# A change to a kernel

A Trainium2 kernel in raw Bass. Each change is traced through the code before it is run; then its result is given, and at the end why.

## The inputs

From the reference program:

~~~python
kernel_name = 'mk_adj_preln_d2_adj_r2_26a72e'
_drawn_inputs = setup_inputs
def setup_inputs(seed: int=0):
    np.random.seed(seed)
    _w = jnp.asarray
    def _rec_inputs():
        import jax
        import jax.numpy as jnp
        _gk = jax.random.key(seed)
        x = -0.000929 + 1 * jax.random.normal(jax.random.fold_in(_gk, 1), (8192, 128), jnp.float32)
        _a = jax.random.bernoulli(jax.random.fold_in(_gk, 2), 0.00195312, (8192, 8192))
        _a = jnp.logical_or(_a, jnp.swapaxes(_a, -1, -2))
        _a = jnp.logical_or(_a, jnp.eye(8192, dtype=bool))
        adj = _a.astype(jnp.int32)
        return (x, adj)
    x, adj = _rec_inputs()
    def _L0_gnn_setup():
        import jax, jax.numpy as jnp
        import numpy as np
        N = 4096
        IN = 128
        OUT = 128
        THR = 0.0001
        ALPHA = 0.2
        NEG = -1000000000.0
        key = jax.random.key(seed)
        k1, k2, k3, k4 = jax.random.split(key, 4)
        inp = jax.random.normal(k1, (N, IN), jnp.float32)
        W = jax.random.normal(k2, (IN, OUT), jnp.float32) * (1.414 * np.sqrt(2.0 / (IN + OUT)))
        a = jax.random.normal(k3, (2 * OUT, 1), jnp.float32) * (1.414 * np.sqrt(2.0 / (2 * OUT + 1)))
        adj = jax.random.randint(k4, (N, N), 0, 2, jnp.int32)
        return {'input': inp, 'W': W, 'a': a, 'adj': adj, 'M': N}
    _L0_gnn_all = _L0_gnn_setup()
    _L0_gnn_in = {k: v for k, v in _L0_gnn_all.items() if k in ('W', 'a')}
    del _L0_gnn_all
    def _L1_gnn_setup():
        import jax, jax.numpy as jnp
        import numpy as np
        ALPHA = 0.2
        NEG_INF = -9000000000000000.0
        key = jax.random.key(seed)
        k1, k2, k3, k4 = jax.random.split(key, 4)
        N, F_IN, F_OUT = (4096, 128, 128)
        h = jax.random.normal(k1, (N, F_IN), dtype=jnp.float32)
        adj = jax.random.randint(k2, (N, N), 0, 2, dtype=jnp.int32)
        W = jax.random.normal(k3, (F_IN, F_OUT), dtype=jnp.float32) * (1.414 / np.sqrt(F_IN))
        a = jax.random.normal(k4, (2 * F_OUT, 1), dtype=jnp.float32) * (1.414 / np.sqrt(2 * F_OUT))
        return {'h': h, 'adj': adj, 'W': W, 'a': a}
    _L1_gnn_all = _L1_gnn_setup()
    _L1_gnn_in = {k: v for k, v in _L1_gnn_all.items() if k in ('W', 'a')}
    del _L1_gnn_all
    return {'x': x, 'adj': adj, 'L0_gnn_W': _L0_gnn_in['W'], 'L0_gnn_a': _L0_gnn_in['a'], 'L1_gnn_W': _L1_gnn_in['W'], 'L1_gnn_a': _L1_gnn_in['a']}
def setup_inputs(seed=0):
    import zlib
    import numpy as np
    out = dict(_drawn_inputs(seed))
    spreads = {}
    factors = {'L1_gnn_a': 8.0}
    for name, (base, spread) in spreads.items():
        noise = np.random.default_rng([zlib.crc32(name.encode()), seed]).standard_normal(out[name].shape)
        drawn = base * np.exp(spread * noise) if base else spread * noise
        out[name] = jnp.asarray(drawn.astype(out[name].dtype))
    for name, factor in factors.items():
        out[name] = (out[name] * factor).astype(out[name].dtype)
    return out
~~~

## The kernel

This version passes the check below. Parts that the changes do not touch are left out, as marked.

~~~python
from contextlib import ExitStack
import concourse.bass as bass
from concourse import mybir
ALU = mybir.AluOpType
ACT = mybir.ActivationFunctionType
AX = mybir.AxisListType
F32 = mybir.dt.float32
BF16 = mybir.dt.bfloat16
U8 = mybir.dt.uint8
U16 = mybir.dt.uint16
I32 = mybir.dt.int32
N = 8192
F = 128
P = 128
T = N // P
FZ = F + 1
ALPHA = 0.2
THR = 1e-4
EPS = 1e-5
CH = 2048
NC = N // CH
SLOTS = 2
BP = P // 4
ADJS = 3
ACCS = 3
UJ = 8
U = T // UJ
UC = U // NC
Q = 16
QT = T // Q
QN = QT * P
XP = 4
UN = 6
LEAD = 4
LOOPS = (T - LEAD) // UN
G = 8
GW = G * P
NG = T // G
BK = 4
HALVES = 2
COLS = 2
LC = N // BK // COLS
CT = T // COLS
SBT = 8
SUBS = CT // SBT
NSUB = T // SBT
PIECES = HALVES * BK * BK
NA = 6
ER = 5
RING = 4
FOLDS = 8
CB = CH // P
STEEP = 200.0
FAST_SPREAD = 85.0
SHIFT = 30.0
MARGIN = 0.01
SMALL = 1e-30
NEVER = 1e30
def kernel_program(nc, x, adj, W0, a0, W1, a1, out):
    ctx = ExitStack()
    def sb(name, shape, dt=F32):
        return ctx.enter_context(nc.sbuf_tensor(name, shape, dt))
    def ps(name, cols):
        return ctx.enter_context(nc.psum_tensor(name, [P, cols], F32))
    sems = {}
    def sem(name):
        if name not in sems:
            sems[name] = ctx.enter_context(nc.semaphore(name))
        return sems[name]
    with ctx:
        arena = sb("arena", [P, 5 * N])
        def part(start, size):
            return arena[:, start:start + size]
        d_row = part(0, N)
        r_row = part(N, N)
        row2 = r_row
        weights = [part((2 + i) * N, N) for i in range(SLOTS)]
        adj_buf = [part(4 * N + i * CH, CH).bitcast(I32) for i in range(ADJS)]
        wT = [part(4 * N + ADJS * CH + i * UJ * P, UJ * P) for i in range(2)]
        h_all = sb("h_all", [P, T, FZ])
        half_step = sb("half_step", [P, 1])
        ident = sb("ident", [P, P])
        ones = sb("ones", [P, P])
        a_three = sb("a_three", [P, 3])
        rows_of = sb("rows_of", [P, BK, P])
        cnt = [sb(f"cnt{i}", [P, BK, G, COLS]) for i in range(2)]
        quarter_counts = sb("quarter_counts", [P, BK, G])
        inv = sb("inv", [P, G])
        fl = sb("fl", [P, G])
        mean_row = sb("mean_row", [P, F])
        sd_col = sb("sd_col", [P, T, 3])
        D_col = sb("D_col", [P, T])
        rho_col = sb("rho_col", [P, T])
        r_col = sb("r_col", [P, T])
        low_exp = sb("low_exp", [P, 2])
        at_risk = sb("at_risk", [P, T])
        path = sb("path", [P, 2], I32)
        path_f = sb("path_f", [P, 2])
        lin = sb("lin", [P, T])
        top = sb("top", [P, 1])
        low = sb("low", [P, 1])
        base = sb("base", [P, 1])
        exp_bias = sb("exp_bias", [P, 2])
        flag = sb("flag", [P, 3])
        edges_kept = sb("edges_kept", [P, 1])
        z_part = sb("z_part", [P, SLOTS, NC])
        cnt_part = sb("cnt_part", [P, SLOTS, NC])
        v_part = sb("v_part", [P, NC])
        v_top = sb("v_top", [P, 4])
        neg_m = sb("neg_m", [P, SLOTS])
        z_sum = sb("z_sum", [P, UN])
        n_edges = sb("n_edges", [P, UN])
        theta = sb("theta", [P, UN])
        scale = sb("scale", [P, UN])
        empty = sb("empty", [P, UN])
        x_res = sb("x_res", [P, ACCS, F])
        h_res = sb("h_res", [P, ACCS, F])
        y = sb("y", [P, F])
        y_exp = sb("y_exp", [P, F])
        rest = sb("rest", [P, F])
        x_out = sb("x_out", [P, ACCS, F])
        psum = ps("psum", 8 * 512)
        def bank(i, banks=1):
            return psum[:, i * 512:(i + banks) * 512]
        turn = [bank(0, 2), bank(2, 2)]
        acc = [bank(4 + i) for i in range(ACCS)]
        spare = bank(7)
        x_mid = nc.dram_tensor("x_mid", [N, F], F32, kind="Internal").ap()
        h_mid = nc.dram_tensor("h_mid", [N, F], F32, kind="Internal").ap()
        r_mid = nc.dram_tensor("r_mid", [1, N], F32, kind="Internal").ap()
        d_mid = nc.dram_tensor("d_mid", [1, N], F32, kind="Internal").ap()
        edgesT = nc.dram_tensor("edgesT", [NG * NSUB, P, SBT * GW], U8, kind="Internal").ap()
        packs = [part(h * CT * P, CT * P) for h in range(HALVES)]
        pack_bytes = [w.bitcast(U8).rearrange("p (a w k) -> p k a w", a=BK, k=BK) for w in packs]
        pack_words = [w.rearrange("p (a m j) -> p m a j", a=BK, j=BP) for w in packs]
        edges = part(2 * N, ER * SBT * GW // 4)
        edge_words = edges.rearrange("p (s b h i) -> p s h b i", s=ER, b=SBT, h=HALVES)
        edge_bytes = edges.bitcast(U8).rearrange("p (s b n k) -> p s b k n", s=ER, b=SBT, k=BK)
        edge_blocks = edges.bitcast(U8).rearrange("p (s w) -> p s w", s=ER)
        adj_in = [part(4 * N - (NA - i) * LC, LC).bitcast(I32) for i in range(NA)]
        assert 2 * N + ER * SBT * GW // 4 <= 4 * N - NA * LC
        adj_in_loaded = [sem(f"adj_in_loaded{i}") for i in range(NA)]
        masked = sem("masked")
        turned = sem("edges_turned")
        edges_stored = [sem(f"edges_stored{i}") for i in range(ER)]
        adj_pieces = adj.rearrange("(a t i) (b c n) -> t a c b i n", a=BK, i=BP, b=BK, c=COLS)
        def rows_in(ap):
            return ap.rearrange("(b t j) f -> b j t f", b=BK, j=BP)
        def each_quarter():
            return [(b, slice(b * BP, (b + 1) * BP)) for b in range(BK)]
        def piece(n):
            g, r = n // (COLS * PIECES), n % (COLS * PIECES)
            c, r = r // PIECES, r % PIECES
            h, k, a = r // (BK * BK), r // BK % BK, r % BK
            return g, c, h, k, a
        def load_piece(pool, n):
            g, c, h, k, a = piece(n)
            if n >= NA:
                pool.wait_ge(masked, n - NA + 1)
            pool.dma_start(adj_in[n % NA], adj_pieces[g * G + 2 * k + h, a, c])\
                .then_inc(adj_in_loaded[n % NA], 16)
        def mask_piece(act, n):
            g, c, h, k, a = piece(n)
            act.wait_ge(adj_in_loaded[n % NA], 16 * (n // NA + 1))
            if n >= PIECES and k == 0 and a == 0:
                act.wait_ge(turned, turn_number(n // PIECES - 1, h, SUBS - 1))
            nc.scalar.activation(pack_bytes[h][:, k, a], adj_in[n % NA],
                                 ACT.Sigmoid, bias=half_step[:, 0:1], scale=STEEP,
                                 accum_out=cnt[g % 2][:, a, 2 * k + h, c:c + 1]).then_inc(masked, 1)
        def turn_number(chunk, h, s):
            return chunk * HALVES * SUBS + h * SUBS + s + 1
        def turn_edges(dve, chunk, h, s):
            block = chunk * SUBS + s
            if s == 0:
                dve.wait_ge(masked, chunk * PIECES + (h + 1) * BK * BK)
            if block >= ER and h == 0:
                dve.wait_ge(edges_stored[block % ER], 16 * (block // ER))
            nc.vector.transpose(edge_words[:, block % ER, h],
                                pack_words[h][:, s * SBT:(s + 1) * SBT])\
                .then_inc(turned, 1)
        def constants():
            made = sem("constants_made")
            with nc.Block() as block:
                @block.gpsimd
                def _(pool):
                    nc.gpsimd.memset(ident[:], 0.0).then_inc(made, 1)
                    pool.wait_ge(made, 1)
                    nc.gpsimd.affine_select(out=ident[:], in_=ident[:], compare_op=ALU.not_equal, fill=1.0,
                                            base=0, pattern=[[-1, P]], channel_multiplier=1).then_inc(made, 1)
                    pool.wait_ge(made, 2)
                    nc.gpsimd.memset(rows_of[:], 0.0).then_inc(made, 1)
                    pool.wait_ge(made, 3)
                    for a in range(BK):
                        for b in range(BK):
                            q = slice(b * BP, (b + 1) * BP)
                            nc.gpsimd.tensor_copy(rows_of[q, a, a * BP:(a + 1) * BP], ident[q, q])
                @block.vector
                def _(dve):
                    nc.vector.memset(ones[:], 1.0)
                    nc.vector.memset(a_three[:, 2:3], 1.0)
                    nc.vector.memset(half_step[:], -STEEP / 2)
        def prepare(layer, x_in, W_in, a_in):
            first = layer == 0
            x_all = part(N, N).rearrange("p (t f) -> p t f", f=F)
            hn = x_all
            at = 4 * N
            hnT = [part(at + i * QN, QN) for i in range(2)]
            at += 2 * QN
            st = part(at, 6 * T).rearrange("p (t k) -> p t k", k=6)
            at += 6 * T
            mean, var, std, rstd, tmp, d_valid, invalid = [part(at + i * T, T) for i in range(7)]
            at += 7 * T
            W_ext = part(at, F + 3)
            at += F + 4
            WT = part(at, P)
            at += P
            d_rows, r_rows = [part(at + i * P, P) for i in range(2)]
            at += 2 * P
            mean_cols = part(at, P)
            at += P
            extremes = part(at, 3)
            extreme = part(at + 4, 1)
            extreme_diag = part(at + 8, 3)
            hn_sum = part(at + 12, 1)
            hn_sums = part(at + 16, Q)
            at += 16 + Q
            assert at <= 5 * N
            hn_ps = [bank(i) for i in range(2)]
            h_ps = [bank(2 + 2 * i, 2).rearrange("p (t c) -> p t c", c=256)[:, :, 0:F + 3] for i in range(2)]
            ps_a, ps_b = bank(6), bank(7)
            x_view = x_in.rearrange("(t p) f -> p t f", p=P)
            h_view = h_mid.rearrange("(t p) f -> p t f", p=P)
            n = "prep_"
            def wait(eng, sm, per_layer, value):
                eng.wait_ge(sm, layer * per_layer + value)
            x_loaded = [sem(n + f"x_loaded{i}") for i in range(XP)]
            w_loaded = sem(n + "w_loaded")
            chain = sem(n + f"vector_chain{layer}")
            W_turned = sem(n + "W_turned")
            WT_ready = sem(n + "WT_ready")
            Wa_done = sem(n + "Wa_done")
            W_ext_ready = sem(n + "W_ext_ready")
            var_ready = sem(n + "var_ready")
            std_ready = sem(n + "std_ready")
# ... lines 245 to 263 left out
            TQ = T // XP
            with nc.Block() as block:
                @block.sync
                def _(sp):
                    sp.dma_start(W_ext[:, 0:F], W_in).then_inc(w_loaded, 16)
                    sp.dma_start(a_three[:, 0:1], a_in[0:F, :]).then_inc(w_loaded, 16)
                    sp.dma_start(a_three[:, 1:2], a_in[F:2 * F, :]).then_inc(w_loaded, 16)
                    for i in range(XP):
                        c = slice(i * TQ, (i + 1) * TQ)
                        if first:
                            for b, rows in each_quarter():
                                sp.dma_start(x_all[rows, c, :], rows_in(x_in)[b, :, c, :]).then_inc(x_loaded[i], 16)
                        else:
                            sp.dma_start(x_all[:, c, :], x_view[:, c, :]).then_inc(x_loaded[i], 16)
                    if first:
                        for q in range(Q):
                            wait(sp, h_kept, 2 * Q, 2 * (q + 1))
                            sp.dma_start(h_view[:, q * QT:(q + 1) * QT, :], h_all[:, q * QT:(q + 1) * QT, 0:F])\
                                .then_inc(h_stored, 16)
                    wait(sp, rows_ready, 2, 1)
                    sp.dma_start(d_mid.rearrange("o (b t j) -> (o t) b j", b=BK, j=BP),
                                 d_rows[0:T, :].rearrange("t (b j) -> t b j", b=BK)).then_inc(rows_stored, 16)
                    wait(sp, rows_ready, 2, 2)
                    sp.dma_start(r_mid.rearrange("o (t p) -> (o t) p", p=P), r_rows[0:T, :]).then_inc(rows_stored, 16)
                    wait(sp, rows_stored, 32, 32)
                    if first:
                        sp.wait_ge(h_stored, 16 * Q)
                @block.gpsimd
                def _(pool):
                    if first:
                        for m in range(PIECES + NA):
                            load_piece(pool, m)
                        for i in range(NA):
                            pool.wait_ge(adj_in_loaded[i], 16 * len(range(i, PIECES + NA, NA)))
                @block.vector
                def _(dve):
                    links = [0]
                    def link(ins):
                        links[0] += 1
                        ins.then_inc(chain, 1)
                        dve.wait_ge(chain, links[0])
                    def variance(i):
                        wait(dve, x_loaded[i], 16 * BK, 16 * BK if first else 16)
                        c = slice(i * TQ, (i + 1) * TQ)
                        for t in range(i * TQ, (i + 1) * TQ):
                            last = nc.vector.bn_stats(st[:, t, :], x_all[:, t, :])
# ... lines 310 to 312 left out
                        link(nc.vector.tensor_tensor(var[:, c], st[:, c, 2], st[:, c, 5], ALU.add))
                        nc.vector.tensor_scalar(mean[:, c], mean[:, c], 0.5, None, ALU.mult)
                        link(nc.vector.tensor_tensor(tmp[:, c], tmp[:, c], tmp[:, c], ALU.mult))
                        link(nc.vector.scalar_tensor_tensor(var[:, c], tmp[:, c], F / 4.0, var[:, c],
# ... lines 317 to 319 left out
                    def inverse(i):
                        c = slice(i * TQ, (i + 1) * TQ)
                        wait(dve, std_ready, XP, i + 1)
                        link(nc.vector.reciprocal(rstd[:, c], std[:, c]))
                        link(nc.vector.tensor_tensor(tmp[:, c], rstd[:, c], rstd[:, c], ALU.mult))
                        link(nc.vector.tensor_tensor(tmp[:, c], tmp[:, c], var[:, c], ALU.mult))
                        link(nc.vector.tensor_scalar(tmp[:, c], tmp[:, c], -0.5, 1.5, ALU.mult, ALU.add))
                        link(nc.vector.tensor_tensor(rstd[:, c], rstd[:, c], tmp[:, c], ALU.mult))
                    def normalise(q):
                        for t in range(q * QT, (q + 1) * QT):
                            last = nc.vector.tensor_scalar(hn[:, t, :], x_all[:, t, :], mean[:, t:t + 1],
                                                           rstd[:, t:t + 1], ALU.subtract, ALU.mult)
                        last.then_inc(hn_ready, 1)
# ... lines 333 to 350 left out
                    if first:
                        nc.vector.tensor_scalar(invalid, sd_col[:, :, 2], 0.0, None, ALU.is_equal)
                    else:
                        nc.vector.tensor_scalar(invalid, d, 0.0, None, ALU.mult)
                    link(nc.vector.tensor_reduce(extremes[:, 1:2], d, AX.X, ALU.min))
                    nc.vector.tensor_scalar(extremes[:, 1:2], extremes[:, 1:2], -1.0, None, ALU.mult)
                    nc.vector.tensor_reduce(extremes[:, 2:3], invalid, AX.X, ALU.max).then_inc(extremes_ready, 1)
                    nc.vector.scalar_tensor_tensor(d_valid, invalid, -NEVER, d, ALU.mult, ALU.add)\
                        .then_inc(d_valid_ready, 1)
                    wait(dve, extremes_turned, 1, 1)
                    link(nc.vector.tensor_reduce(extreme[0:3, :], ps_a[0:3, 0:P], AX.X, ALU.max))
                    nc.vector.tensor_scalar(extreme_diag[0:3, :], ident[0:3, 0:3], extreme[0:3, 0:1], None, ALU.mult)\
                        .then_inc(extreme_ready, 1)
                    wait(dve, extreme_spread, 1, 1)
                    nc.vector.tensor_copy(top[:], ps_b[:, 0:1])
                    nc.vector.tensor_copy(flag[:, 1:2], ps_b[:, 2:3])
                    link(nc.vector.tensor_scalar(low[:], ps_b[:, 1:2], -1.0, None, ALU.mult))
                    nc.vector.tensor_scalar(base[:], low[:], -1.0, None, ALU.add)
                    nc.vector.tensor_scalar(exp_bias[:, 0:1], top[:], -ALPHA, SHIFT, ALU.mult, ALU.add)
                    nc.vector.tensor_scalar(exp_bias[:, 1:2], top[:], ALPHA - 1.0, None, ALU.mult)
                    nc.vector.tensor_scalar(lin[:], sd_col[:, :, 0], top[:, 0:1], 0.0, ALU.add, ALU.max)\
                        .then_inc(lin_ready, 1)
                    wait(dve, d_turned, 1, 1)
                    nc.vector.tensor_copy(d_rows[0:T, :], ps_a[0:T, 0:P]).then_inc(rows_ready, 1)
                    link(nc.vector.tensor_tensor(flag[:, 0:1], top[:], low[:], ALU.subtract))
                    link(nc.vector.tensor_scalar(flag[:, 2:3], flag[:, 0:1], FAST_SPREAD, None, ALU.is_gt))
                    link(nc.vector.tensor_tensor(flag[:, 2:3], flag[:, 2:3], flag[:, 1:2], ALU.max))
                    if first:
# ... lines 379 to 385 left out
                    if not first:
                        wait(dve, hnT_ready, Q, Q)
                        link(nc.vector.tensor_reduce(hn_sum, hn_sums, AX.X, ALU.add))
                        nc.vector.tensor_scalar(mean_cols, ones[:], hn_sum, 1.0 / N, ALU.mult, ALU.mult)\
                            .then_inc(mean_ready, 1)
                        dve.wait_ge(mean_done, 1)
                        nc.vector.tensor_copy(mean_row[:], hn_ps[0][:, 0:F])
                @block.scalar
                def _(act):
                    def deviation(i):
                        c = slice(i * TQ, (i + 1) * TQ)
                        wait(act, var_ready, XP, i + 1)
                        nc.scalar.activation(std[:, c], var[:, c], ACT.Sqrt).then_inc(std_ready, 1)
                    def keep(q):
                        tiles = slice(q * QT, (q + 1) * QT)
                        wait(act, h_done, Q, q + 1)
                        nc.scalar.activation(h_all[:, tiles, 0:F], h_ps[q % 2][:, :, 0:F], ACT.Identity)\
                            .then_inc(h_kept, 1)
                        nc.scalar.activation(sd_col[:, tiles, :], h_ps[q % 2][:, :, F:F + 3], ACT.Identity)\
                            .then_inc(h_kept, 1)
                    if first:
                        for m in range(NA):
                            mask_piece(act, m)
                    deviation(0)
                    for q in range(Q):
                        if q % (Q // XP) == 0 and q // (Q // XP) < XP - 1:
                            deviation(q // (Q // XP) + 1)
                        wait(act, hn_turned, Q, q + 1)
                        nc.scalar.activation(hnT[q % 2], hn_ps[q % 2], ACT.Relu, accum_out=hn_sums[:, q:q + 1])\
                            .then_inc(hnT_ready, 1)
                        if first:
                            for m in range(NA + 2 * q, min(NA + 2 * q + 2, PIECES)):
                                mask_piece(act, m)
                        if q >= 1:
                            keep(q - 1)
                    keep(Q - 1)
                    wait(act, lin_ready, 1, 1)
                    nc.scalar.activation(r_col[:], lin[:], ACT.Exp, scale=ALPHA - 1.0).then_inc(r_ready, 1)
                    nc.scalar.activation(D_col[:], sd_col[:, :, 1], ACT.Exp, scale=ALPHA, bias=exp_bias[:, 0:1])
                    nc.scalar.activation(rho_col[:], sd_col[:, :, 1], ACT.Exp, scale=1.0 - ALPHA, bias=exp_bias[:, 1:2])
                    nc.scalar.activation(low_exp[:, 0:1], low[:], ACT.Exp, scale=ALPHA, bias=exp_bias[:, 0:1])
                    nc.scalar.activation(low_exp[:, 1:2], low[:], ACT.Exp, scale=1.0 - ALPHA, bias=exp_bias[:, 1:2])
                @block.tensor
                def _(pe):
                    def turn_hn(q):
                        wait(pe, hn_ready, Q, q + 1)
                        if q >= 2:
                            wait(pe, hnT_ready, Q, q - 1)
                        for i in range(QT):
                            last = nc.tensor.transpose(hn_ps[q % 2][:, i * P:(i + 1) * P], hn[:, q * QT + i, :], ident[:])
                        last.then_inc(hn_turned, 1)
                    def products(q):
                        wait(pe, hnT_ready, Q, q + 1)
                        if q >= 2:
                            wait(pe, h_kept, 2 * Q, 2 * (q - 1))
                        for i in range(QT):
                            last = nc.tensor.matmul(h_ps[q % 2][:, i, :], hnT[q % 2][:, i * P:(i + 1) * P],
                                                    W_ext, start=True, stop=True)
                        last.then_inc(h_done, 1)
                    wait(pe, w_loaded, 48, 48)
                    nc.tensor.transpose(ps_a[:, 0:P], W_ext[:, 0:F], ident[:]).then_inc(W_turned, 1)
                    wait(pe, WT_ready, 1, 1)
                    nc.tensor.matmul(ps_b[:, 0:3], WT, a_three[:], start=True, stop=True).then_inc(Wa_done, 1)
                    turn_hn(0)
                    wait(pe, W_ext_ready, 1, 1)
                    for q in range(Q):
                        if q + 1 < Q:
                            turn_hn(q + 1)
                        products(q)
                    wait(pe, extremes_ready, 1, 1)
                    nc.tensor.transpose(ps_a[0:3, 0:P], extremes, ident[:]).then_inc(extremes_turned, 1)
                    wait(pe, extreme_ready, 1, 1)
                    nc.tensor.matmul(ps_b[:, 0:3], ones[0:3, :], extreme_diag[0:3, :], start=True, stop=True)\
                        .then_inc(extreme_spread, 1)
                    wait(pe, d_valid_ready, 1, 1)
                    nc.tensor.transpose(ps_a[0:T, 0:P], d_valid, ident[:]).then_inc(d_turned, 1)
                    wait(pe, lin_ready, 1, 1)
                    wait(pe, r_ready, 1, 1)
                    nc.tensor.transpose(ps_b[0:T, 0:P], r_col[:], ident[:]).then_inc(r_turned, 1)
                    if not first:
                        pe.wait_ge(mean_ready, 1)
                        nc.tensor.matmul(hn_ps[0][:, 0:F], mean_cols, W_ext[:, 0:F], start=True, stop=True)\
                            .then_inc(mean_done, 1)
        def general_path(layer, x_in, x_to):
# ... lines 470 to 474 left out
            LK = 2 * NC
# ... lines 476 to 497 left out
            SHIFT_LINKS = 4
            TILE_LINKS = SHIFT_LINKS + (3 if first else 1)
            FINISH_LINKS = 3
            RES = 32 if first else 16
            x_view = rows_in(x_in).rearrange("b j t f -> t b j f") if first else x_in.rearrange("(t p) f -> t p f", p=P)
            h_view = h_mid.rearrange("(t p) f -> t p f", p=P)
            out_view = x_to.rearrange("(t p) f -> t p f", p=P) if first else rows_in(x_to).rearrange("b j t f -> t b j f")
            adj_view = adj.rearrange("(a t i) (c n) -> t c a i n", a=BK, i=BP, n=CH)
            def chunk(c):
                return slice(c * CH, (c + 1) * CH)
            def steps(eng, step):
                for st in range(LEAD):
                    step(0, st)
                with eng.Fori(0, LOOPS) as it:
                    for r in range(UN):
                        step(it, LEAD + r)
                for st in range(LEAD + LOOPS * UN, T + 3):
                    step(0, st)
            def wait(eng, sm, it, per_step, value):
                if value > 0:
                    eng.wait_ge(sm, it * (UN * per_step) + value)
            def runs(st, lag):
                return 0 <= st - lag < T
            def wait_adj(eng, it, st, i):
                no = st * LK + i
                eng.wait_ge(adj_loaded[no % ADJS], it * (UN * LK // ADJS * 16) + (no // ADJS + 1) * 16)
            def wait_slot(eng, it, st, c):
                wait(eng, turned, it, U, (st - SLOTS) * U + (c + 1) * UC if st >= SLOTS else 0)
            def wait_moved(eng, it, st, u):
                if u < 0:
                    st, u = st - 1, u + U
                wait(eng, by_act, it, U, (st - 1) * U + u + 1 if st >= 1 else 0)
            def sync_rows(sp):
# ... lines 531 to 548 left out
                if not first:
                    sp.dma_start(h_mid.rearrange("(t p) f -> p t f", p=P), h_all[:, :, 0:F]).then_inc(h_kept, 16)
                    sp.wait_ge(h_kept, 16)
                h_rows = h_mid.rearrange("(q m b j) f -> b m j q f", m=BK, b=BK, j=BP)
                for b in range(BK):
                    for m in range(BK):
                        sp.dma_start(h_all[m * BP:(m + 1) * BP, b * T // BK:(b + 1) * T // BK, 0:F], h_rows[b, m])\
                            .then_inc(h_restored, 16)
                steps(sp, step)
# ... lines 558 to 560 left out
                def move_unit(it, st, u):
                    if runs(st, 1):
                        wait(act, turned, it, U, (st - 1) * U + u + 1)
                        wait(act, summed, it, U, (st - 1) * U + u - 1)
                        nc.scalar.activation(wT[u % 2], turn[u % 2], ACT.Identity)\
                            .then_inc(by_act, 1)
# ... lines 567 to 584 left out
            def tensor_rows(pe):
                def turn_unit(it, st, u):
# ... lines 587 to 593 left out
                    for b in range(UJ):
                        j = (u * UJ + b) * P
                        last = nc.tensor.transpose(turn[u % 2][:, b * P:(b + 1) * P],
                                                   weights[(st - 1) % SLOTS][:, j:j + P], ident[:])
                    last.then_inc(turned, 1)
                def sum_unit(it, st, u):
                    wait_moved(pe, it, st, u)
                    if u == 0:
                        wait(pe, acc_read, it, 1, st - ACCS)
                    for b in range(UJ):
                        j = u * UJ + b
                        last = nc.tensor.matmul(acc[(st - 1) % ACCS][:, 0:F], wT[u % 2][:, b * P:(b + 1) * P],
                                                h_all[:, j, 0:F], start=(j == 0), stop=(j == T - 1))
                    last.then_inc(summed, 1)
                def step(it, st):
                    if runs(st, 1):
                        for u in range(U + 1):
                            if u < U:
                                turn_unit(it, st, u)
                            if u >= 1:
                                sum_unit(it, st, u - 1)
                pe.wait_ge(h_restored, 16 * BK * BK)
                steps(pe, step)
            def vector_rows(dve):
                def link(ins, sm, it, per_step, value):
                    ins.then_inc(sm, 1)
                    wait(dve, sm, it, per_step, value)
                def tlink(ins, it, st, i):
                    link(ins, tile_link, it, TILE_LINKS, st * TILE_LINKS + i)
                def flink(ins, it, st, i):
                    link(ins, finish_link, it, FINISH_LINKS, (st - 2) * FINISH_LINKS + i)
                def probe(it, st, c):
                    w = weights[st % SLOTS][:, chunk(c)]
                    wait_adj(dve, it, st, c)
                    wait_slot(dve, it, st, c)
                    nc.vector.scalar_tensor_tensor(w, adj_buf[(st * LK + c) % ADJS], 0.0, row2[:, chunk(c)],
                                                   ALU.is_gt, ALU.mult).then_inc(adj_used, 1)
                    wait(dve, adj_used, it, LK, st * LK + c + 1)
                    nc.vector.tensor_reduce(v_part[:, c:c + 1], w, AX.X, ALU.max).then_inc(probe_link, 1)
                    wait(dve, probe_link, it, NC, st * NC + c + 1)
                    nc.vector.tensor_scalar(w, w, 0.0, None, ALU.is_gt, ALU.add,
                                            accum_out=cnt_part[:, st % SLOTS, c:c + 1]).then_inc(probed, 1)
                def shift(it, st):
                    wait(dve, probed, it, NC, (st + 1) * NC)
                    tlink(nc.vector.tensor_reduce(v_top[:, 0:1], v_part[:], AX.X, ALU.max), it, st, 1)
                    tlink(nc.vector.tensor_scalar(v_top[:, 1:2], v_top[:, 0:1], base[:, 0:1], None, ALU.add),
                          it, st, 2)
                    tlink(nc.vector.tensor_tensor(v_top[:, 2:3], v_top[:, 1:2],
                                                  sd_col[:, bass.ds(it * UN + st, 1), 0], ALU.add), it, st, 3)
                    tlink(nc.vector.scalar_tensor_tensor(v_top[:, 3:4], v_top[:, 2:3], ALPHA, v_top[:, 2:3],
                                                         ALU.mult, ALU.max), it, st, 4)
                    nc.vector.tensor_scalar(neg_m[:, st % SLOTS:st % SLOTS + 1], v_top[:, 3:4], -1.0, -MARGIN,
                                            ALU.mult, ALU.add).then_inc(m_ready, 1)
                def lrelu(it, st, c):
                    w = weights[st % SLOTS][:, chunk(c)]
                    nc.vector.tensor_scalar(w, d_row[:, chunk(c)], sd_col[:, bass.ds(it * UN + st, 1), 0], None,
                                            ALU.add).then_inc(lrelu_link, 1)
                    wait(dve, lrelu_link, it, NC, st * NC + c + 1)
                    nc.vector.scalar_tensor_tensor(w, w, ALPHA, w, ALU.mult, ALU.max).then_inc(lrelu_done, 1)
                def mask(it, st, c):
                    w = weights[st % SLOTS][:, chunk(c)]
                    wait_adj(dve, it, st, NC + c)
                    wait(dve, e_ready, it, NC, st * NC + c + 1)
                    nc.vector.scalar_tensor_tensor(w, adj_buf[(st * LK + NC + c) % ADJS], 0.0, w, ALU.max, ALU.min,
                                                   accum_out=z_part[:, st % SLOTS, c:c + 1]).then_inc(adj_used, 1)
                def row_sums(it, st):
                    b = slice(st % UN, st % UN + 1)
                    wait(dve, adj_used, it, LK, (st + 1) * LK)
                    if first:
# ... lines 663 to 665 left out
                    if first:
                        tlink(ins, it, st, SHIFT_LINKS + 2)
                        tlink(nc.vector.tensor_scalar(theta[:, b], z_sum[:, b], THR, None, ALU.mult),
                              it, st, SHIFT_LINKS + 3)
                    else:
                        tlink(ins, it, st, SHIFT_LINKS + 1)
                def threshold(it, st, c):
                    w = weights[st % SLOTS][:, chunk(c)]
                    nc.vector.scalar_tensor_tensor(w, w, theta[:, st % UN:st % UN + 1], w, ALU.is_ge, ALU.mult)\
                        .then_inc(thresholded, 1)
                def finish(it, st):
                    g = st - 2
                    a = acc[g % ACCS]
                    b = slice(g % UN, g % UN + 1)
                    z = z_sum[:, b]
                    wait(dve, summed, it, U, (g + 1) * U)
                    flink(nc.vector.tensor_scalar(scale[:, b], z, SMALL, None, ALU.max), it, st, 1)
                    flink(nc.vector.reciprocal(scale[:, b], scale[:, b]), it, st, 2)
                    no = g // ACCS
# ... lines 685 to 691 left out
                    if no >= 1:
                        dve.wait_ge(stored[g % ACCS], it * (UN // ACCS * 16) + no * 16)
                    flink(nc.vector.tensor_scalar(empty[:, b], z, 0.0, None, ALU.is_le), it, st, 3)
                    nc.vector.scalar_tensor_tensor(x_out[:, g % ACCS], a[:, 0:F], scale[:, b], x_res[:, g % ACCS],
                                                   ALU.mult, ALU.add).then_inc(acc_read, 1)
# ... lines 697 to 699 left out
                def finish_elu(it, st):
                    g = st - 2
                    wait(dve, y_exp_ready, it, 1, g + 1)
                    link(nc.vector.tensor_scalar(rest[:], y_exp[:], -1.0, None, ALU.add),
                         rest_link, it, 2, g * 2 + 1)
                    if g >= ACCS:
                        dve.wait_ge(stored[g % ACCS], it * (UN // ACCS * 16) + g // ACCS * 16)
                    link(nc.vector.scalar_tensor_tensor(rest[:], y[:], 0.0, rest[:], ALU.max, ALU.add),
                         rest_link, it, 2, g * 2 + 2)
                    nc.vector.tensor_tensor(x_out[:, g % ACCS], rest[:], x_res[:, g % ACCS], ALU.add)\
                        .then_inc(out_ready, 1)
# ... lines 711 to 728 left out
                dve.wait_ge(d_loaded, 16)
                nc.vector.tensor_scalar(row2, d_row, base[:, 0:1], 0.0, ALU.subtract, ALU.max).then_inc(row_link, 1)
                dve.wait_ge(row_link, 1)
                steps(dve, step)
            def pool_rows(pool):
                pass
            return sync_rows, scalar_rows, tensor_rows, vector_rows, pool_rows
        def acc_tile(g, k):
            b = bank(g % 2 * (G // 2) + k // 2)
            return b[:, k % 2 * 256:k % 2 * 256 + FZ]
        def sums_of(g):
            four = bank(g % 2 * (G // 2), G // 2).rearrange("p (k c) -> p k c", c=256)
            return four[:, :, F]
        def counts_at(g):
            return bank(g % 2 * (G // 2))[:, 160:160 + G]
        def r_of(g):
            return r_row[:, g * GW:(g + 1) * GW].rearrange("p (k n) -> p k n", k=BK)
        def load_r(sp, r_loaded, i):
            c = slice(i * GW, (i + 1) * GW) if i < 2 else slice(2 * GW, N)
            sp.dma_start(r_row[:, c], r_mid[:, c].partition_broadcast(P)).then_inc(r_loaded[i], 16)
        def fold(h_folded, i):
            D = D_col[:].rearrange("p (t o) -> p t o", o=1)
            if i == 0:
                nc.vector.tensor_copy(h_all[:, :, F:FZ], D)
            c = slice(i * T // FOLDS, (i + 1) * T // FOLDS)
            nc.vector.tensor_tensor(h_all[:, c, 0:F], h_all[:, c, 0:F], D[:, c].to_broadcast([P, T // FOLDS, F]),
                                    ALU.mult).then_inc(h_folded, 1)
        def form_tile(g, j, wT):
            return nc.vector.scalar_tensor_tensor(wT.rearrange("p (k n) -> p k n", k=BK), r_of(g),
                                                  rho_col[:, j:j + 1], edge_bytes[:, (g * NSUB + j // SBT) % ER, j % SBT],
                                                  ALU.max, ALU.mult)
        def sum_tile(g, j, wT):
            for k in range(G):
                last = nc.tensor.matmul(acc_tile(g, k), wT[:, k * P:(k + 1) * P], h_all[:, j, :],
                                        start=(j == 0 and k % 2 == 0), stop=(j == T - 1), skip_group_check=True)
            return last
        def tiles(ap):
            return ap.rearrange("p (t f) -> p t f", t=G)
        def fast_path_0(x_in, x_to):
            n = "f0_"
# ... lines 769 to 791 left out
            def sync_rows(sp):
                def store_block(block):
                    sp.wait_ge(turned, turn_number(block // SUBS, HALVES - 1, block % SUBS))
                    sp.dma_start(edgesT[block], edge_blocks[:, block % ER]).then_inc(edges_stored[block % ER], 16)
                def store_out(g):
                    sp.wait_ge(out_ready, g + 1)
                    sp.dma_start(out_view[g], tiles(ye)).then_inc(stored, 16)
                def load_residuals(g):
                    if g >= 1:
                        sp.wait_ge(acc_read, g)
                    sp.dma_start(tiles(hr), h_view[g]).then_inc(hr_loaded, 16)
                    if g >= 1:
                        sp.wait_ge(out_ready, g)
                    for b, rows in each_quarter():
                        sp.dma_start(tiles(xr)[rows], x_view[b, :, g * G:(g + 1) * G, :]).then_inc(xr_loaded, 16)
                load_r(sp, r_loaded, 0)
                for chunk in range(1, NG * COLS + 1):
                    for i in range(PIECES):
                        if i in (4, 7, 10, 13):
                            store_block((chunk - 1) * SUBS + (i - 4) // 3)
                        if chunk == 1 and i == 14:
                            load_r(sp, r_loaded, 1)
                            load_r(sp, r_loaded, 2)
                        if chunk % COLS == 0:
                            g = chunk // COLS - 1
                            if i == 2 and g >= 1:
                                store_out(g - 1)
# ... lines 819 to 824 left out
            def scalar_rows(act):
                def elu(g):
                    act.wait_ge(acc_read, g + 1)
                    nc.scalar.activation(ye, yy, ACT.Relu, scale=-1.0).then_inc(y_neg_ready, 1)
                    act.wait_ge(y_neg_ready, g + 1)
                    nc.scalar.activation(ye, ye, ACT.Exp, scale=-1.0).then_inc(y_exp_ready, 1)
                for chunk in range(1, NG * COLS):
                    for i in range(PIECES):
                        mask_piece(act, chunk * PIECES + i)
                        if chunk % COLS == 1 and chunk > 1 and i == 26:
                            elu(chunk // COLS - 1)
                elu(NG - 1)
            def tensor_rows(pe):
                def join_counts(g):
                    pe.wait_ge(quartered, g + 1)
                    for a in range(BK):
                        last = nc.tensor.matmul(counts_at(g), rows_of[:, a, :], quarter_counts[:, a, :],
                                                start=False, stop=(a == BK - 1), skip_group_check=True)
                    last.then_inc(counted, 1)
# ... lines 844 to 854 left out
            def vector_rows(dve):
                links = [0]
                def link(ins):
                    links[0] += 1
                    ins.then_inc(chain, 1)
                    dve.wait_ge(chain, links[0])
                def scales(g):
                    eight = slice(g * G, (g + 1) * G)
                    nc.vector.tensor_scalar(fl[:], r_col[:, eight], low_exp[:, 1:2], low_exp[:, 0:1],
                                            ALU.max, ALU.mult)
                    dve.wait_ge(summed, (g + 1) * T)
                    link(nc.vector.tensor_scalar(inv[:], sums_of(g), SMALL, None, ALU.max))
                    nc.vector.scalar_tensor_tensor(at_risk[:, eight], sums_of(g), THR * 1.001, fl[:],
                                                   ALU.mult, ALU.is_gt)
                    link(nc.vector.reciprocal(inv[:], inv[:]))
                    dve.wait_ge(counted, g + 1)
                    link(nc.vector.tensor_tensor(inv[:], inv[:], counts_at(g), ALU.mult))
                    dve.wait_ge(hr_loaded, 16 * (g + 1))
                def scaled(g, k):
                    cols = slice(k * F, (k + 1) * F)
                    return nc.vector.scalar_tensor_tensor(yy[:, cols], acc_tile(g, k)[:, 0:F], inv[:, k:k + 1],
                                                          hr[:, cols], ALU.mult, ALU.add)
# ... lines 877 to 925 left out
                nc.vector.tensor_reduce(flag[:, 0:1], at_risk[:], AX.X, ALU.max)
            def pool_rows(pool):
                for n in range(PIECES + NA, NG * COLS * PIECES):
                    load_piece(pool, n)
            return sync_rows, scalar_rows, tensor_rows, vector_rows, pool_rows
        def weigh_risk():
            ready, counted = sem("risk_counted"), sem("risk_flagged")
            with nc.Block() as block:
                @block.tensor
                def _(pe):
                    nc.tensor.matmul(spare[:, 0:1], ones[:], flag[:, 0:1], start=True, stop=True).then_inc(ready, 1)
                @block.vector
                def _(dve):
                    dve.wait_ge(ready, 1)
                    nc.vector.tensor_scalar(flag[:, 1:2], spare[:, 0:1], 0.0, None, ALU.is_gt).then_inc(counted, 1)
                    dve.wait_ge(counted, 1)
                    nc.vector.tensor_tensor(path_f[:, 0:1], edges_kept[:], flag[:, 1:2], ALU.max).then_inc(counted, 1)
                    dve.wait_ge(counted, 2)
                    nc.vector.tensor_copy(path[:, 0:1], path_f[:, 0:1])
        def fast_path_1(x_in, x_to):
# ... lines 946 to 964 left out
                def load_block(block):
                    if block >= ER:
                        sp.wait_ge(formed, (block - ER + 1) * SBT)
                    sp.dma_start(edge_blocks[:, block % ER], edgesT[block]).then_inc(edges_loaded[block % ER], 16)
                def store_out(g):
                    sp.wait_ge(acc_read, g + 1)
                    for b, rows in each_quarter():
                        sp.dma_start(out_view[b, :, g * G:(g + 1) * G, :], tiles(xo)[rows]).then_inc(stored, 16)
                def load_residual(g):
                    if g >= 1:
                        sp.wait_ge(acc_read, g)
                    sp.dma_start(tiles(xr), x_view[g]).then_inc(res_loaded, 16)
# ... lines 977 to 990 left out
            def scalar_rows(act):
                pass
            def tensor_rows(pe):
                for g in range(NG):
                    for j in range(T):
                        m = g * T + j
                        if j == 0 and g >= 2:
                            pe.wait_ge(acc_read, g - 1)
                        if g == 0 and j % (T // FOLDS) == 0:
                            pe.wait_ge(h_folded, j // (T // FOLDS) + 1)
                        pe.wait_ge(formed, m + 1)
                        sum_tile(g, j, wTs[m % RING]).then_inc(summed, 1)
            def vector_rows(dve):
                links = [0]
                def link(ins):
                    links[0] += 1
                    ins.then_inc(chain, 1)
                    dve.wait_ge(chain, links[0])
# ... lines 1009 to 1044 left out
                finish(NG - 1)
            def pool_rows(pool):
                pass
            return sync_rows, scalar_rows, tensor_rows, vector_rows, pool_rows
        def run_paths(layer, fast, general):
            def unless_flagged(eng, which):
                flagged = eng.value_load(path[0:1, layer:layer + 1], min_val=0, max_val=1)
                with eng.If(flagged < 1):
                    fast[which](eng)
            def if_flagged(eng, which):
                flagged = eng.value_load(path[0:1, layer:layer + 1], min_val=0, max_val=1)
                with eng.If(flagged > 0):
                    general[which](eng)
            for choose in (unless_flagged, if_flagged):
                if choose is if_flagged and layer == 0:
                    weigh_risk()
                with nc.Block() as block:
                    @block.sync
                    def _(sp):
                        choose(sp, 0)
                    @block.scalar
                    def _(act):
                        choose(act, 1)
                    @block.tensor
                    def _(pe):
                        choose(pe, 2)
                    @block.vector
                    def _(dve):
                        choose(dve, 3)
                    @block.gpsimd
                    def _(pool):
                        choose(pool, 4)
        constants()
# ... lines 1078 to 1081 left out
_INS = ['x', 'adj', 'L0_gnn_W', 'L0_gnn_a', 'L1_gnn_W', 'L1_gnn_a']
_OUTS = [((8192, 128), 'float32')]
def kernel(**inputs):
# ... lines 1085 to 1090 left out
    for name in _INS:
        a = _np.ascontiguousarray(inputs[name])
        arrays[f"in_{name}_dram"] = a
        args.append(nc.dram_tensor(f"in_{name}_dram", a.shape, _mybir.dt.from_np(a.dtype), kind="ExternalInput").ap())
    for i, (shape, dtype) in enumerate(_OUTS):
        dt = _mybir.dt.from_np(_np.dtype(dtype))
        args.append(nc.dram_tensor(f"out_{i}_dram", shape, dt, kind="ExternalOutput").ap())
# ... lines 1098 to 1102 left out
~~~

## The check

Each version is built for the chip and then run in the instruction-level simulator with its race detector on. The run must end, and the outputs must be finite and agree with the reference within bounds. A version can fail by a data race, a semaphore race, a deadlock, NaN or inf, wrong values, a read of memory that it has not written, or a refusal by the build. The simulator fills memory that was never written with NaN and refuses most reads of bytes that still belong to an earlier tile.

## Change 1, to the kernel above

~~~diff
--- before.py
+++ after.py
@@ -79,6 +79,7 @@
         wT = [part(4 * N + ADJS * CH + i * UJ * P, UJ * P) for i in range(2)]
         h_all = sb("h_all", [P, T, FZ])
         half_step = sb("half_step", [P, 1])
+        piece_rows = sb("piece_rows", [P, T * BK * COLS], I32)
         ident = sb("ident", [P, P])
         ones = sb("ones", [P, P])
         a_three = sb("a_three", [P, 3])
@@ -143,7 +144,7 @@
         masked = sem("masked")
         turned = sem("edges_turned")
         edges_stored = [sem(f"edges_stored{i}") for i in range(ER)]
-        adj_pieces = adj.rearrange("(a t i) (b c n) -> t a c b i n", a=BK, i=BP, b=BK, c=COLS)
+        adj_pieces = adj.rearrange("r (w n) -> (r w) n", n=LC)
         def rows_in(ap):
             return ap.rearrange("(b t j) f -> b j t f", b=BK, j=BP)
         def each_quarter():
@@ -157,7 +158,9 @@
             g, c, h, k, a = piece(n)
             if n >= NA:
                 pool.wait_ge(masked, n - NA + 1)
-            pool.dma_start(adj_in[n % NA], adj_pieces[g * G + 2 * k + h, a, c])\
+            column = ((g * G + 2 * k + h) * BK + a) * COLS + c
+            pool.indirect_dma_start(adj_in[n % NA], None, adj_pieces,
+                                    bass.IndirectOffsetOnAxis(ap=piece_rows[:, column:column + 1], axis=0))\
                 .then_inc(adj_in_loaded[n % NA], 16)
         def mask_piece(act, n):
             g, c, h, k, a = piece(n)
@@ -190,13 +193,21 @@
                     pool.wait_ge(made, 2)
                     nc.gpsimd.memset(rows_of[:], 0.0).then_inc(made, 1)
                     pool.wait_ge(made, 3)
+                    for b in range(BK):
+                        q = slice(b * BP, (b + 1) * BP)
+                        pool.wait_ge(made, 3 + b)
+                        nc.gpsimd.iota(piece_rows[q, :].rearrange("p (t a c) -> p t a c", a=BK, c=COLS),
+                                       pattern=[[BP * BK * COLS, T], [N // BK * BK * COLS, BK], [1, COLS]],
+                                       base=b * COLS, channel_multiplier=BK * COLS).then_inc(made, 1)
+                    pool.wait_ge(made, 3 + BK)
+                @block.vector
+                def _(dve):
+                    nc.vector.memset(ones[:], 1.0)
+                    dve.wait_ge(made, 3)
                     for a in range(BK):
                         for b in range(BK):
                             q = slice(b * BP, (b + 1) * BP)
-                            nc.gpsimd.tensor_copy(rows_of[q, a, a * BP:(a + 1) * BP], ident[q, q])
-                @block.vector
-                def _(dve):
-                    nc.vector.memset(ones[:], 1.0)
+                            nc.vector.tensor_copy(rows_of[q, a, a * BP:(a + 1) * BP], ident[q, q])
                     nc.vector.memset(a_three[:, 2:3], 1.0)
                     nc.vector.memset(half_step[:], -STEEP / 2)
         def prepare(layer, x_in, W_in, a_in):
~~~

### Trace

1. The diff, hunk by hunk.
   - Hunk 1: new SBUF tensor `piece_rows`, [128, T*BK*COLS] = [128, 512] I32, 2048 bytes per partition.
   - Hunk 2: `adj_pieces` becomes a flat view [(r w), n] with n = LC = 1024, shape [65536, 1024].
   - Hunk 3: `load_piece` issues an indirect gather. It uses `piece_rows[:, column]`, the same `adj_in[n % NA]`, and the same 16 on `adj_in_loaded[n % NA]`.
   - Hunk 4: in `constants`, the pool runs four `iota` instructions with increments on `made`. The 16 `rows_of` copies move to the vector engine behind `dve.wait_ge(made, 3)`.

2. Space. Bytes per partition:
   - `arena` 163840 and `h_all` 33024 give 196864.
   - `half_step` 4, `ident` 512, `ones` 512, `a_three` 12, `rows_of` 2048 give 199952.
   - The two `cnt` 512, `quarter_counts` 128, `inv` and `fl` 64, `mean_row` 512 give 201168.
   - `sd_col` 768, `D_col`, `rho_col` and `r_col` 768, `low_exp` 8, `at_risk` 256, `path` and `path_f` 16, `lin` 256 give 203240.
   - `top`, `low` and `base` 12, `exp_bias` 8, `flag` 12, `edges_kept` 4, `z_part` and `cnt_part` 64, `v_part` and `v_top` 32, `neg_m` 8, five [P, 6] tensors 120 give 203500.
   - `x_res` and `h_res` 3072, `y`, `y_exp` and `rest` 1536, `x_out` 1536 give 209644.
   - With `piece_rows` the total is 211692. The Trainium skill's page "SBUF — State Buffer" gives 224 KiB less 16 KiB of descriptor scratch, about 208 KiB, so about 1,200 bytes remain. If each small tensor were rounded to 32 bytes, about 372 more would go, giving 212064. It still fits, narrowly.

3. Addressing of the old load. `adj_pieces[t, a, c]` was [b, i, n], spread over partition p = 32b + i. The source row is a*2048 + t*32 + i. The first column is b*2048 + c*1024. In units of 1024 elements, with eight per row, the flat index is 8*(2048a + 32t + i) + 2b + c = 16384a + 256t + 8i + 2b + c.

4. Addressing of the new table. The pattern is `[[BP*BK*COLS, T], [N // BK * BK * COLS, BK], [1, COLS]]` = [[256, 64], [16384, 4], [1, 2]]. With `base=b * COLS` = 2b and `channel_multiplier` 8, the value is 2b + 256t + 16384a + c + 8*channel. This equals step 3 if the channel is i, counted from the instruction's first partition.
   - Is it counted that way? For b = 3 an absolute count would add 8*96 = 768. At a = 3, t = 63, i = 31, c = 1 the index would be 66303, beyond 65535.
   - The Trainium skill does not state iota's channel origin. Its page on DVE state says flops go by a channel counted from the start partition, but that concerns another engine.
   - The operand is a 32-partition slice, and the instruction encoding has a start address and a channel count, which favours the relative reading. This remains a residual risk, not a finding.

5. Table column. `column = ((g*G + 2k + h)*BK + a)*COLS + c` matches the `(t a c)` order.
   - n = 0: g, c, h, k, a are all 0, column 0. At partition 37 (b = 1, i = 5) the value is 2 + 40 = 42. The old load used row 5, column 2048, which is 5*8 + 2 = 42.
   - n = 300: g = 300//64 = 4, remainder 44. Then c = 1 and remainder 12, so h = 0, k = 3, a = 0. t = 38 and column = 38*8 + 1 = 305. At partition 0 the value is 256*38 + 1 = 9729. The old load used row 1216 and the second 1024 columns, 1216*8 + 1 = 9729.
   - n = 511: g = 7, c = 1, h = 1, k = 3, a = 3, t = 63, column 511. At partition 127 the value is 49152 + 16128 + 248 + 6 + 1 = 65535, the last row of the view.
   - All values are below 2^24, so fp32 arithmetic would still be exact. The largest step, 16384, fits 16 bits.

6. The gather operands. The destination is [128, 1024] I32 and the source has 1024 elements per row, with one int32 index per partition. Both sides are I32, so there is no cast. The skill's DMA page assigns indirect DMAs to GpSimd, where `pool` issues them. The destination partitions come from dim 0 only. Source indices select disjoint rows, and each destination partition is written once, so the duplicate-scatter warning does not bear on it. Each row is one 4096-byte run, far below any descriptor limit.

7. Load ordering. Slot reuse still has `pool.wait_ge(masked, n - NA + 1)`: n = 6 waits masked 1, n = 300 waits 295, and n = 511 waits 506. The reader waits `16 * (n // NA + 1)` on its slot's semaphore. Could two loads on one slot share an in-flight count? Load n is issued only after mask n - 6, which itself waited for load n - 6 to reach its full multiple. The counts therefore remain exact. `prepare` still waits for all 38 early loads.

8. Is `piece_rows` complete before it is read? `iota` b waits `made` 3 + b and increments to 4 + b, giving 4, 5, 6, 7. The pool then executes `pool.wait_ge(made, 3 + BK)`, value 7, before leaving the block. All four quarters are written, 32 partitions by 512 columns each. The first gather is later on the same pool queue, so that wait orders even the descriptor cores' read of the indices. Nothing rewrites the table. It lies outside `arena`, so no aliasing view covers it.

9. The moved copies. `memset(ident)` makes 1, `affine_select` makes 2 and `memset(rows_of)` makes 3, with a wait between each. When `made` is 3, both `ident` and the zeroed `rows_of` have landed, so `dve.wait_ge(made, 3)` covers the copy's RAW and WAW. Later increments only raise the value, and the chained waits prevent an iota from supplying the third count. Each copy reads `ident[q, q]` and writes `rows_of[q, a, ...]`, both starting at partition 32b, and the 16 outputs are disjoint. Meanwhile the pool writes only `piece_rows`.

10. Is `rows_of` finished before its use? `join_counts` reads it on the tensor engine much later, behind `pe.wait_ge(quartered, g + 1)`, after the `constants` block and all of `prepare`. Vector-engine link waits in `prepare` follow the copies on a strict FIFO engine, and the tensor engine waits on vector increments such as `extremes_ready`. The copies are thus older than increments already observed.

11. Deadlock in `constants`: the pool waits only on its own increments, and the vector engine waits once on value 3, which the pool always reaches. There is no cycle. Part of `fast_path_0` is left out. The printed users of `adj_pieces` are only in `load_piece`, and the general path uses its own `adj_view`.

12. Weighing. No printed line yields a fault. The riskiest new access is the gather's read of `piece_rows`, ordered by `pool.wait_ge(made, 3 + BK)` and matched to the old addresses by the sums in step 5. The residual risks are iota's channel origin on a partition slice and the space margin of about 1,200 bytes. The forecast is that the check passes.

Verdict before the run: it passes the check (chance of passing: 82 in 100).

### Result

The version passed the check. It also gave the right result on a Trainium2 chip.

## Why change 1 passed

A near version failed with a data race:

~~~text
RaceCondition: Serialization hazard (Pool instruction with Q7 core 2 writing SBUF partitions 32-47 then Pool instruction with Q7 core 0 writing SBUF partitions 32-47): the earlier instruction is Pool instruction #7 and engine Pool is only synchronized with Pool instructions through #5 when the current instruction issues; two Q7 cores both reading, or both writing, the same 16 SBUF partitions at the same time can corrupt data and hang the Pool engine (seen on trn2 hardware). Make the Pool engine wait for the earlier instruction's completion before it issues the current one.
Earlier instruction:
[cut]
~~~

From that version to this one:

~~~diff
--- before.py
+++ after.py
@@ -191,18 +191,22 @@
                     nc.gpsimd.affine_select(out=ident[:], in_=ident[:], compare_op=ALU.not_equal, fill=1.0,
                                             base=0, pattern=[[-1, P]], channel_multiplier=1).then_inc(made, 1)
-                    for q in range(BK):
-                        nc.gpsimd.iota(piece_rows[q * BP:(q + 1) * BP, :].rearrange("p (t a c) -> p t a c", a=BK, c=COLS),
-                                       pattern=[[BP * BK * COLS, T], [N // BK * BK * COLS, BK], [1, COLS]],
-                                       base=q * COLS, channel_multiplier=BK * COLS)
                     pool.wait_ge(made, 2)
                     nc.gpsimd.memset(rows_of[:], 0.0).then_inc(made, 1)
                     pool.wait_ge(made, 3)
+                    for b in range(BK):
+                        q = slice(b * BP, (b + 1) * BP)
+                        pool.wait_ge(made, 3 + b)
+                        nc.gpsimd.iota(piece_rows[q, :].rearrange("p (t a c) -> p t a c", a=BK, c=COLS),
+                                       pattern=[[BP * BK * COLS, T], [N // BK * BK * COLS, BK], [1, COLS]],
+                                       base=b * COLS, channel_multiplier=BK * COLS).then_inc(made, 1)
+                    pool.wait_ge(made, 3 + BK)
+                @block.vector
+                def _(dve):
+                    nc.vector.memset(ones[:], 1.0)
+                    dve.wait_ge(made, 3)
                     for a in range(BK):
                         for b in range(BK):
                             q = slice(b * BP, (b + 1) * BP)
-                            nc.gpsimd.tensor_copy(rows_of[q, a, a * BP:(a + 1) * BP], ident[q, q])
-                @block.vector
-                def _(dve):
-                    nc.vector.memset(ones[:], 1.0)
+                            nc.vector.tensor_copy(rows_of[q, a, a * BP:(a + 1) * BP], ident[q, q])
                     nc.vector.memset(a_three[:, 2:3], 1.0)
                     nc.vector.memset(half_step[:], -STEEP / 2)
~~~

The place that could break most easily is the four `iota` calls. Each writes a 32-partition slice on Pool, near full-height writes of `ident` and `rows_of`. For a slice starting at partition 32, core 0 serves partitions 32-47. For an instruction starting at 0, core 2 serves them.

The near version issued its iotas directly after `affine_select`, before `pool.wait_ge(made, 2)`. The message shows core 2, then core 0, writing 32-47 with no wait. It does not name the calls; by elimination over the printed lines the pair is `affine_select` and the iota with `q` = 1. The first memset was already covered by `pool.wait_ge(made, 1)`, and the `rows_of` memset by `pool.wait_ge(made, 3)` before the copies. Those iotas also had no increment, so the following `rows_of` memset was not ordered after them (not run separately).

Here the first iota follows `pool.wait_ge(made, 3)`, when all three full-height writes are complete. The `3 + b` waits chain the iotas, and `pool.wait_ge(made, 3 + BK)`, value 7, completes the table before the gathers. The deciding rule comes from the message: two Q7 cores must not write the same 16 partitions at once. The different buffers do not help. The GPSIMD page supports it in part: consecutive Pool instructions are not a barrier between cores.

The trace in hindsight. Steps 8 and 9 decided it: they quote the waits and count `made` to 3 and then 7. They treat those waits as data ordering only. The trace never asks which Q7 core serves each slice, so the hazard on partitions 32-47 is closed by lines it quotes but for a reason it does not give; step 12 names the gather as riskiest instead. Step 4 left the channel origin as a guess; the correct result on the chip settles it as relative to the slice. The build settles that step 2's total of 211692 bytes fits. Step 11 notes that part of `fast_path_0` is left out.

To carry over. When a Pool compute instruction on a partition slice that does not start at 0 is added beside full-height Pool instructions, work out the Q7 core for each 16 partitions from each operand's start. Check for a completion wait between them, even when the buffers differ.
